# Hand-synchronised masked attention with residual and layer norm: split-precision scores, slot-planned auxiliary PSUM work, and a batch loop with first and last trips peeled

A Trainium2 kernel in raw Bass, reviewed for correctness before it was run.

## The reference

~~~python
import numpy as np
import jax
import jax.numpy as jnp
def _softmax(x, axis=-1):
    return jax.nn.softmax(x, axis=axis)
def _gelu(x):
    return jax.nn.gelu(x, approximate=True)
def _silu(x):
    return jax.nn.silu(x)
def _sigmoid(x):
    return jax.nn.sigmoid(x)
def _layernorm(x, axis=-1, eps=1e-05):
    m = jnp.mean(x, axis=axis, keepdims=True)
    v = jnp.var(x, axis=axis, keepdims=True)
    return (x - m) / jnp.sqrt(v + eps)
def _scatter_add(tgt, idx, src, axis=0):
    return tgt.at[idx].add(src)
def _segment_sum(src, seg, n):
    return jax.ops.segment_sum(src, seg, n)
kernel_name = 'mk_adj_resnorm_d1_adj_r2_4d28b4'
def setup_inputs(seed: int=0):
    np.random.seed(seed)
    _w = jnp.asarray
    def _rec_inputs():
        import jax
        import jax.numpy as jnp
        _gk = jax.random.key(seed)
        x = -0.0002928 + 1 * jax.random.normal(jax.random.fold_in(_gk, 1), (8, 1024, 256), jnp.float32)
        _a = jax.random.bernoulli(jax.random.fold_in(_gk, 2), 0.0078125, (8, 1024, 1024))
        adj = _a
        return (x, adj)
    x, adj = _rec_inputs()
    def _L0_gnn_setup():
        import jax, jax.numpy as jnp
        import numpy as np
        QUERY_DIM = 256
        HEADS = 4
        DIM_HEAD = 64
        INNER = HEADS * DIM_HEAD
        B, N = (4, 1024)
        key = jax.random.key(seed)
        ks = jax.random.split(key, 6)
        s = 1.0 / np.sqrt(QUERY_DIM)
        x = jax.random.normal(ks[0], (B, N, QUERY_DIM), dtype=jnp.float32)
        adjacency_mask = jax.random.randint(ks[1], (B, N, N), 0, 2) > 0
        Wq = jax.random.normal(ks[2], (QUERY_DIM, INNER), dtype=jnp.float32) * s
        Wk = jax.random.normal(ks[3], (QUERY_DIM, INNER), dtype=jnp.float32) * s
        Wv = jax.random.normal(ks[4], (QUERY_DIM, INNER), dtype=jnp.float32) * s
        Wo = jax.random.normal(ks[5], (INNER, QUERY_DIM), dtype=jnp.float32) * (1.0 / np.sqrt(INNER))
        bo = jnp.zeros((QUERY_DIM,), dtype=jnp.float32)
        return {'x': x, 'adjacency_mask': adjacency_mask, 'Wq': Wq, 'Wk': Wk, 'Wv': Wv, 'Wo': Wo, 'bo': bo}
    _L0_gnn_all = _L0_gnn_setup()
    _L0_gnn_in = {k: v for k, v in _L0_gnn_all.items() if k in ('Wq', 'Wk', 'Wv', 'Wo', 'bo')}
    del _L0_gnn_all
    return {'x': x, 'adj': adj, 'L0_gnn_Wq': _L0_gnn_in['Wq'], 'L0_gnn_Wk': _L0_gnn_in['Wk'], 'L0_gnn_Wv': _L0_gnn_in['Wv'], 'L0_gnn_Wo': _L0_gnn_in['Wo'], 'L0_gnn_bo': _L0_gnn_in['bo']}
def reference(x, adj, L0_gnn_Wq, L0_gnn_Wk, L0_gnn_Wv, L0_gnn_Wo, L0_gnn_bo):
    import jax
    import jax.numpy as jnp
    def _L0_gnn_ref(x, adjacency_mask, Wq, Wk, Wv, Wo, bo):
        import jax, jax.numpy as jnp
        import numpy as np
        QUERY_DIM = 256
        HEADS = 4
        DIM_HEAD = 64
        INNER = HEADS * DIM_HEAD
        B, N = (4, 1024)
        scale = DIM_HEAD ** (-0.5)
        def split_heads(t):
            b, n, _ = t.shape
            return t.reshape(b, n, HEADS, DIM_HEAD).transpose(0, 2, 1, 3)
        q = split_heads(x @ Wq)
        k = split_heads(x @ Wk)
        v = split_heads(x @ Wv)
        sim = jnp.einsum('bhid,bhjd->bhij', q, k) * scale
        neg = -jnp.finfo(sim.dtype).max
        sim = jnp.where(adjacency_mask[:, None, :, :], sim, neg)
        attn = jax.nn.softmax(sim, axis=-1)
        out = jnp.einsum('bhij,bhjd->bhid', attn, v)
        out = out.transpose(0, 2, 1, 3).reshape(x.shape[0], x.shape[1], INNER)
        return out @ Wo + bo
    x = _layernorm(x + _L0_gnn_ref(x, adj, L0_gnn_Wq, L0_gnn_Wk, L0_gnn_Wv, L0_gnn_Wo, L0_gnn_bo), axis=-1)
    return x
_drawn_inputs = setup_inputs
def setup_inputs(seed=0):
    import zlib
    import numpy as np
    out = dict(_drawn_inputs(seed))
    spreads = {'L0_gnn_bo': (0.0, 0.1)}
    factors = {}
    for name, (base, spread) in spreads.items():
        noise = np.random.default_rng([zlib.crc32(name.encode()), seed]).standard_normal(out[name].shape)
        drawn = base * np.exp(spread * noise) if base else spread * noise
        out[name] = jnp.asarray(drawn.astype(out[name].dtype))
    for name, factor in factors.items():
        out[name] = (out[name] * factor).astype(out[name].dtype)
    return out
~~~

## The kernel

A first version; none has passed the check yet.

The kernel computes four-head masked attention, output projection, residual add and layer norm for eight batches, with five engines coordinated only by counted semaphores. Q and K are split into float32r high and low parts. The row maximum is folded into the score matmul as an extra contraction row, and a mask of -2^100 makes rows without neighbours come out uniform. A per-slot plan interleaves projections, maxima, row sums and output projections of neighbouring steps through two shared PSUM banks. The six middle batches run in a hardware loop.

~~~python
from contextlib import ExitStack
import concourse.bass as bass
from concourse import mybir
F32 = mybir.dt.float32
F32R = mybir.dt.float32r
BF16 = mybir.dt.bfloat16
U8 = mybir.dt.uint8
ALU = mybir.AluOpType
ACT = mybir.ActivationFunctionType
AX_X = mybir.AxisListType.X
P = 128
HALF = 512
BIG = 2.0 ** 100
EPS = 1e-5
def slot_plan(pp):
    maxima = {1: [0], 2: [1], 3: [2], 4: [3, 4], 5: [5], 6: [6, 7]}
    plan = []
    for s in range(8):
        items = [("max", (i, h, f)) for i in maxima.get(s, []) for h in range(2) for f in range(2)]
        more = []
        if s == 3:
            more += [("l", 0), ("l", 1)]
        if s == 7:
            more += [("mt", 0), ("mt", 1)]
        more += [("prj", k) for k in {4: [0], 5: [1, 2], 6: [3]}.get(s, [])]
        if pp == 1:
            more += [("v", c) for c in {3: [0], 5: [1], 7: [2]}.get(s, [])]
        else:
            more += [("v", c) for c in {1: [3]}.get(s, [])]
            more += [("o", c) for c in {5: [0], 6: [1], 7: [2, 3]}.get(s, [])]
        if s == 7:
            items, more = more, []
        cuts = [[], [], [], []]
        for n, x in enumerate(items):
            cuts[n * 4 // max(len(items), 4)].append(x)
        for n, x in enumerate(more):
            cuts[4 - len(more) + n].append(x)
        plan.append(cuts)
    return plan
PLANS = [slot_plan(0), slot_plan(1)]
class AuxBanks:
    def __init__(self, banks):
        self.banks, self.n, self.reader = banks, 0, [None, None]
    def take(self, engine, reader):
        k = self.n % 2
        self.n += 1
        if self.reader[k] is not None:
            engine.wait_ge(*self.reader[k])
        self.reader[k] = reader
        return self.banks[k]
def masked_attention_residual_norm(nc, xt, x, adj, adjt, wq, wk, wv, wo, bo, out):
    B, N, D = x.shape
    H = 4
    DH = D // H
    PAIRS = H // 2
    T = N // P
    KT = D // P
    SCALE = DH ** -0.5
    RING = 4
    assert T == 8 and KT == 2 and DH == 64 and PAIRS == 2 and N == 2 * HALF
    xt_v = xt.rearrange("b (k p) n -> b p k n", p=P)
    x_v = x.rearrange("b (t p) d -> b p t d", p=P)
    out_v = out.rearrange("b (t p) d -> b p t d", p=P)
    adj_v = adj.rearrange("b (c t p) n -> b c p t n", p=P, t=2)
    adjt_v = adjt.rearrange("b (c t p) n -> b c p t n", p=P, t=2)
    w_v = [w.rearrange("(k p) n -> p k n", p=P) for w in (wq, wk, wv, wo)]
    with ExitStack() as ctx:
        def sb(name, shape, dt=F32):
            return ctx.enter_context(nc.sbuf_tensor(name, shape, dt))
        def psum(name, shape):
            return ctx.enter_context(nc.psum_tensor(name, shape, F32))
        def sem(name):
            return ctx.enter_context(nc.semaphore(name))
        w_sb = [sb(f"w{n}", [P, KT, D]) for n in ("q", "k", "v", "o")]
        bias_row = sb("bias_row", [P, D])
        ident = sb("ident", [P, P])
        ident0 = sb("ident0", [P, P])
        ones = sb("ones", [P, DH])
        eps = sb("eps", [P, 1])
        xt_sb = sb("xt_sb", [P, KT, N])
        adj_u8 = [sb(f"adj_u8_{i}", [P, 2, N], U8) for i in range(2)]
        mask_n = sb("mask_n", [P, T, N], BF16)
        mask_t = sb("mask_t", [P, T, N], BF16)
        q1 = [sb(f"q1_{i}", [P, 2, N], F32R) for i in range(2)]
        k1 = [sb(f"k1_{i}", [P, 2, N], F32R) for i in range(2)]
        q2 = [sb(f"q2_{i}", [P, 2, N], F32R) for i in range(2)]
        k2 = [sb(f"k2_{i}", [P, 2, N], F32R) for i in range(2)]
        hi = [sb("q_hi", [P, N], F32R), sb("k_hi", [P, N], F32R)]
        lo = [sb("q_lo", [P, N], F32R), sb("k_lo", [P, N], F32R)]
        v_sb = sb("v_sb", [P, T, D])
        probs = [sb(f"probs{i}", [P, 2, N]) for i in range(RING)]
        psums = sb("psums", [P, 2, N])
        ot = sb("ot", [P, PAIRS, N])
        rsum = sb("rsum", [P, N])
        y = sb("y", [P, T, D])
        mx = sb("mx", [P, T, 2, 2])
        m = sb("m", [P, T, 2])
        stats = sb("stats", [P, T, 6])
        mv = sb("mv", [P, T, 2])
        std = sb("std", [P, T])
        rstd = sb("rstd", [P, T])
        st = [psum(f"st{h}", [P, 2, HALF]) for h in range(2)]
        ot_ps = psum("ot_ps", [P, 2, HALF])
        aux = [psum(f"aux{i}", [P, HALF]) for i in range(2)]
        names = ("w_in bias_in xt_in adj_in0 adj_in1 x_in out_st op_in w_pool apart ident_set const_set sel_set "
                 "st_full pv_done max_full mt_full prj_full v_full l_full o_full "
                 "masked max_red m_done lo_done r_done n_done y_sum y_stat y_aggr y_rstd y_done "
                 "p_ready hi_done mrow_done v_ready ot_raw conv std_done sum_done xb_done")
        S = {n: sem(n) for n in names.split()}
        adj_in = [S["adj_in0"], S["adj_in1"]]
        def n_unit(s, j, h):
            return s * 16 + (2 * j + h + 1)
        def n_tile(s, j):
            return s * T + (j + 1)
        def n_max(s, i, h, f):
            return s * 32 + (4 * i + 2 * h + f + 1)
        def n_half(s, f):
            return s * 2 + (f + 1)
        def n_row(s, f):
            return s * 4 + (2 * f + 2)
        def n_prj(s, k):
            return s * 4 + (k + 1)
        def n_four(b, c):
            return b * 4 + (c + 1)
        def n_conv(b, c, transposed):
            return b * 8 + (4 * transposed + c + 1)
        def reader_of(kind, idx, b, pp):
            s = b * 2 + pp
            if kind == "max":
                return S["max_red"], n_max(s + 1, *idx)
            if kind == "mt":
                return S["mrow_done"], n_row(s + 1, idx)
            if kind == "prj":
                return S["lo_done"], n_prj(s + 2, idx)
            if kind == "v":
                return S["v_ready"], n_four(b + 1 if pp else b, idx)
            if kind == "l":
                return S["r_done"], n_half(s - 1, idx)
            return S["y_sum"], n_four(b - 1, idx)
        def present(kind, idx, b, pp, first, last):
            if kind in ("max", "mt"):
                return not (last and pp == 1)
            if kind == "prj":
                return not last
            if kind == "v":
                return not (last and pp == 1)
            if kind == "l":
                return not (first and pp == 0)
            return not first
        def drive(engine, body):
            body(0, True, False)
            with engine.Fori(1, B - 1) as b:
                body(b, False, False)
            body(B - 1, False, True)
        def wait_apart(engine, semaphore, value):
            engine.wait_ge(semaphore, value)
            if not isinstance(value, int):
                engine.sem_inc(S["apart"], 1)
        block = ctx.enter_context(nc.Block())
        @block.sync
        def _(sp):
            def load_adj(b, c, transposed):
                g = 4 * transposed + c
                if not (isinstance(b, int) and b == 0 and g < 2):
                    wait_apart(sp, S["conv"], b * 8 + (g - 1))
                src = (adjt_v if transposed else adj_v)[b, c]
                sp.dma_start(adj_u8[g % 2][:], src).then_inc(adj_in[g % 2], 16)
            def load_ops(s, par):
                sp.wait_ge(S["hi_done"], n_prj(s, 3))
                sp.wait_ge(S["lo_done"], n_prj(s, 3))
                if not isinstance(s, int) or s >= 2:
                    sp.wait_ge(S["st_full"], n_unit(s - 2, T - 1, 1))
                lohalf, hihalf = slice(0, DH), slice(DH, P)
                for src, dst in (
                    (hi[0][lohalf, :], q1[par][lohalf, 0]), (lo[0][lohalf, :], q1[par][hihalf, 0]),
                    (hi[1][lohalf, :], k1[par][lohalf, 0]), (hi[1][lohalf, :], k1[par][hihalf, 0]),
                    (lo[0][hihalf, :], q1[par][lohalf, 1]), (hi[0][hihalf, :], q1[par][hihalf, 1]),
                    (hi[1][hihalf, :], k1[par][lohalf, 1]), (hi[1][hihalf, :], k1[par][hihalf, 1]),
                    (hi[0][lohalf, :], q2[par][lohalf, 0]), (lo[1][lohalf, :], k2[par][lohalf, 0]),
                    (hi[0][hihalf, :], q2[par][hihalf, 1]), (lo[1][hihalf, :], k2[par][hihalf, 1]),
                ):
                    sp.dma_start(dst.bitcast(F32), src.bitcast(F32)).then_inc(S["op_in"], 16)
            def store(b):
                for f in range(2):
                    wait_apart(sp, S["y_done"], b * T + (T // 2) * (f + 1))
                    h = slice(f * T // 2, (f + 1) * T // 2)
                    sp.dma_start(out_v[b][:, h], y[:, h]).then_inc(S["out_st"], 16)
            def body(b, first, last):
                if not last:
                    wait_apart(sp, S["v_full"], n_four(b, 3))
                    sp.dma_start(xt_sb[:], xt_v[b + 1]).then_inc(S["xt_in"], 16)
                    for c in range(4):
                        load_adj(b + 1, c, False)
                load_ops_next = not last
                if load_ops_next:
                    load_ops(b * 2 + 2, 0)
                if not first:
                    store(b - 1)
                    wait_apart(sp, S["out_st"], b * 32)
                sp.dma_start(y[:], x_v[b]).then_inc(S["x_in"], 16)
                if not last:
                    for c in range(4):
                        load_adj(b + 1, c, True)
                    load_ops(b * 2 + 3, 1)
            sp.dma_start(xt_sb[:], xt_v[0]).then_inc(S["xt_in"], 16)
            for n in range(4):
                sp.dma_start(w_sb[n][:], w_v[n]).then_inc(S["w_in"], 16)
            sp.dma_start(bias_row[:], bo.rearrange("(a d) -> a d", a=1).to_broadcast([P, D])).then_inc(S["bias_in"], 16)
            for c in range(4):
                load_adj(0, c, False)
            load_ops(0, 0)
            for c in range(4):
                load_adj(0, c, True)
            load_ops(1, 1)
            drive(nc.sync, body)
            store(B - 1)
            sp.wait_ge(S["out_st"], B * 32)
        @block.tensor
        def _(pe):
            banks = AuxBanks(aux)
            def scores(s, pp, j, h):
                if h == 0 and j == 0:
                    pe.wait_ge(S["mrow_done"], n_row(s, 1))
                if not (isinstance(s, int) and s == 0 and j == 0):
                    pe.wait_ge(S["p_ready"], s * 16 + (2 * j + h - 1))
                js = slice(j * P, (j + 1) * P)
                for f in range(2):
                    fs = slice(f * HALF, (f + 1) * HALF)
                    nc.tensor.matmul(st[h][:, f], k1[pp][:, h, js], q1[pp][:, h, fs], start=True, stop=False)
                for f in range(2):
                    fs = slice(f * HALF, (f + 1) * HALF)
                    last = nc.tensor.matmul(st[h][:, f], k2[pp][:, h, js], q2[pp][:, h, fs], start=False, stop=True)
                last.then_inc(S["st_full"], 1)
            def attend(s, pp, j, f):
                if f == 0:
                    pe.wait_ge(S["p_ready"], n_unit(s, j, 1))
                    if j % 2 == 0 and pp == 0:
                        pe.wait_ge(S["v_ready"], s * 2 + (j // 2 + 1))
                    if j == 0 and not (isinstance(s, int) and s == 0):
                        pe.wait_ge(S["ot_raw"], n_half(s - 1, 1))
                fs = slice(f * HALF, (f + 1) * HALF)
                for h in range(2):
                    c = (pp * 2 + h) * DH
                    last = nc.tensor.matmul(ot_ps[h * DH:(h + 1) * DH, f], v_sb[:, j, c:c + DH],
                                            probs[j % RING][:, h, fs], start=(j == 0), stop=(j == T - 1))
                if f == 1:
                    last.then_inc(S["pv_done"], 1)
            def item(kind, idx, b, pp):
                s = b * 2 + pp
                bank = banks.take(pe, reader_of(kind, idx, b, pp))
                if kind == "max":
                    i, h, f = idx
                    par = (pp + 1) % 2
                    if i == 0 and h == 0 and f == 0:
                        pe.wait_ge(S["op_in"], s * 192 + 384)
                    nc.tensor.matmul(bank[:], q1[par][:, h, i * P:(i + 1) * P], k1[par][:, h, f * HALF:(f + 1) * HALF],
                                     start=True, stop=True).then_inc(S["max_full"], 1)
                elif kind == "mt":
                    if idx == 0:
                        pe.wait_ge(S["m_done"], s + 2)
                    for t in range(4):
                        last = nc.tensor.transpose(bank[0:2, t * P:(t + 1) * P], m[:, 4 * idx + t, :], ident[:])
                    last.then_inc(S["mt_full"], 1)
                elif kind == "prj":
                    which, f = idx // 2, idx % 2
                    par = pp
                    if idx == 0 and par == 0:
                        pe.wait_ge(S["xt_in"], b * 16 + 32)
                    for k in range(KT):
                        last = nc.tensor.matmul(bank[:], w_sb[which][:, k, par * P:(par + 1) * P],
                                                xt_sb[:, k, f * HALF:(f + 1) * HALF], start=(k == 0), stop=(k == KT - 1))
                    last.then_inc(S["prj_full"], 1)
                elif kind == "v":
                    for t in range(2):
                        j = 2 * idx + t
                        for k in range(KT):
                            last = nc.tensor.matmul(bank[:, t * D:(t + 1) * D], xt_sb[:, k, j * P:(j + 1) * P],
                                                    w_sb[2][:, k, :], start=(k == 0), stop=(k == KT - 1))
                    last.then_inc(S["v_full"], 1)
                elif kind == "l":
                    if idx == 0:
                        pe.wait_ge(S["sum_done"], (s - 1) * (T - 1) + (T - 1))
                    for h in range(2):
                        last = nc.tensor.matmul(bank[h * DH:(h + 1) * DH, :], ones[:], psums[:, h, idx * HALF:(idx + 1) * HALF],
                                                start=True, stop=True)
                    last.then_inc(S["l_full"], 1)
                else:
                    if idx == 0:
                        pe.wait_ge(S["n_done"], n_half(b * 2 - 1, 1))
                    for t in range(2):
                        i = 2 * idx + t
                        for k in range(KT):
                            last = nc.tensor.matmul(bank[:, t * D:(t + 1) * D], ot[:, k, i * P:(i + 1) * P],
                                                    w_sb[3][:, k, :], start=(k == 0), stop=(k == KT - 1))
                    last.then_inc(S["o_full"], 1)
            def body(b, first, last):
                for pp in range(2):
                    s = b * 2 + pp
                    for j in range(T):
                        groups = PLANS[pp][j]
                        for g in range(4):
                            if g < 2:
                                scores(s, pp, j, g)
                            elif j > 0:
                                attend(s, pp, j - 1, g - 2)
                            elif not (first and pp == 0):
                                attend(s - 1, 1 - pp, T - 1, g - 2)
                            for kind, idx in groups[g]:
                                if present(kind, idx, b, pp, first, last):
                                    item(kind, idx, b, pp)
            pe.wait_ge(S["w_in"], 64)
            pe.wait_ge(S["xt_in"], 16)
            pe.wait_ge(S["const_set"], 2)
            for k in range(4):
                item("prj", k, -1, 0)
            for c in range(3):
                item("v", c, -1, 1)
            for k in range(4):
                item("prj", k, -1, 1)
            for i in range(T):
                for h in range(2):
                    for f in range(2):
                        item("max", (i, h, f), -1, 1)
            for f in range(2):
                item("mt", f, -1, 1)
            pe.wait_ge(S["sel_set"], 8)
            drive(nc.tensor, body)
            attend(2 * B - 1, 1, T - 1, 0)
            attend(2 * B - 1, 1, T - 1, 1)
            for f in range(2):
                item("l", f, B, 0)
            for c in range(4):
                item("o", c, B, 0)
        @block.vector
        def _(dve):
            banks = AuxBanks(aux)
            banks.reader = [None, None]
            def bank_of():
                k = banks.n % 2
                banks.n += 1
                return aux[k]
            def mask(s, j, h):
                dve.wait_ge(S["st_full"], n_unit(s, j, h))
                nc.vector.tensor_tensor(out=st[h][:], in0=st[h][:],
                                        in1=mask_t[:, j, :].rearrange("p (a n) -> p a n", a=2),
                                        op=ALU.add).then_inc(S["masked"], 1)
            def norm(b, c):
                for t in range(2 * c, 2 * c + 2):
                    nc.vector.bn_stats(stats[:, t, :], y[:, t, :]).then_inc(S["y_stat"], 1)
            def finish(b):
                wait_apart(dve, S["y_stat"], b * T + T)
                for t in range(T):
                    nc.vector.bn_aggr(mv[:, t, :], stats[:, t, :]).then_inc(S["y_aggr"], 1)
                dve.wait_ge(S["std_done"], b + 1)
                nc.vector.reciprocal(rstd[:], std[:]).then_inc(S["y_rstd"], 1)
                dve.wait_ge(S["y_rstd"], b + 1)
                for t in range(T):
                    nc.vector.tensor_scalar(y[:, t, :], y[:, t, :], mv[:, t, 0:1], rstd[:, t:t + 1],
                                            ALU.subtract, ALU.mult).then_inc(S["y_done"], 1)
            def item(kind, idx, b, pp):
                s = b * 2 + pp
                bank = bank_of()
                if kind == "max":
                    i, h, f = idx
                    if h == 0 and f == 0 and i % 2 == 0:
                        dve.wait_ge(S["conv"], n_conv(b + pp, i // 2, False))
                    if i == 0 and h == 0 and f == 0 and not (isinstance(s, int) and s < 0):
                        dve.wait_ge(S["m_done"], s + 1)
                    wait_apart(dve, S["max_full"], n_max(s + 1, i, h, f))
                    nc.vector.tensor_tensor_reduce(
                        out=bank[:], in0=bank[:], in1=mask_n[:, i, f * HALF:(f + 1) * HALF], scale=1.0,
                        scalar=-3.0e38, op0=ALU.add, op1=ALU.max, accum_out=mx[:, i, h, f:f + 1]).then_inc(S["max_red"], 1)
                    if i == T - 1 and h == 1 and f == 1:
                        dve.wait_ge(S["max_red"], n_max(s + 1, i, h, f))
                        if not (isinstance(s, int) and s < 0):
                            dve.wait_ge(S["mt_full"], n_half(s, 1))
                        nc.vector.tensor_reduce(m[:], mx[:], AX_X, ALU.max).then_inc(S["m_done"], 1)
                elif kind == "prj":
                    which, f = idx // 2, idx % 2
                    fs = slice(f * HALF, (f + 1) * HALF)
                    if idx == 0 and not (isinstance(s, int) and s < -1):
                        dve.wait_ge(S["op_in"], s * 192 + 384)
                    dve.wait_ge(S["hi_done"], n_prj(s + 2, idx))
                    nc.vector.tensor_tensor(out=lo[which][:, fs], in0=bank[:], in1=hi[which][:, fs].bitcast(F32),
                                            op=ALU.subtract).then_inc(S["lo_done"], 1)
                elif kind == "l":
                    fs = slice(idx * HALF, (idx + 1) * HALF)
                    dve.wait_ge(S["l_full"], n_half(s - 1, idx))
                    if not (isinstance(s, int) and s - 1 == 0):
                        dve.wait_ge(S["n_done"], n_half(s - 2, idx))
                    nc.vector.reciprocal(rsum[:, fs], bank[:]).then_inc(S["r_done"], 1)
                    dve.wait_ge(S["r_done"], n_half(s - 1, idx))
                    dve.wait_ge(S["ot_raw"], n_half(s - 1, idx))
                    nc.vector.tensor_tensor(out=ot[:, 1 - pp, fs], in0=ot[:, 1 - pp, fs], in1=rsum[:, fs],
                                            op=ALU.mult).then_inc(S["n_done"], 1)
                elif kind == "o":
                    if idx == 0:
                        dve.wait_ge(S["xb_done"], b)
                    dve.wait_ge(S["o_full"], n_four(b - 1, idx))
                    ys = y[:, 2 * idx:2 * idx + 2, :]
                    nc.vector.tensor_tensor(out=ys, in0=bank[:].rearrange("p (t d) -> p t d", t=2), in1=ys,
                                            op=ALU.add).then_inc(S["y_sum"], 1)
                    dve.wait_ge(S["y_sum"], n_four(b - 1, idx))
                    norm(b - 1, idx)
                    if idx == 3:
                        finish(b - 1)
            def body(b, first, last):
                for pp in range(2):
                    s = b * 2 + pp
                    for j in range(T):
                        for g in range(4):
                            if g < 2:
                                if g == 0 and pp == 0 and j % 2 == 0:
                                    dve.wait_ge(S["conv"], n_conv(b, j // 2, True))
                                mask(s, j, g)
                            for kind, idx in PLANS[pp][j][g]:
                                if present(kind, idx, b, pp, first, last):
                                    item(kind, idx, b, pp)
            dve.wait_ge(S["ident_set"], 1)
            for par in range(2):
                nc.vector.memset(q2[par][DH:P, 0, :].bitcast(F32), 0.0).then_inc(S["sel_set"], 1)
                nc.vector.memset(q2[par][0:DH, 1, :].bitcast(F32), 0.0).then_inc(S["sel_set"], 1)
                nc.vector.tensor_copy(k2[par][DH:P, 0, :], ident[DH:P, DH:DH + 1].to_broadcast([DH, N])).then_inc(S["sel_set"], 1)
                nc.vector.tensor_copy(k2[par][0:DH, 1, :], ident[0:DH, 1:2].to_broadcast([DH, N])).then_inc(S["sel_set"], 1)
            for k in range(4):
                item("prj", k, -1, 0)
            for c in range(3):
                item("v", c, -1, 1)
            for k in range(4):
                item("prj", k, -1, 1)
            for i in range(T):
                for h in range(2):
                    for f in range(2):
                        item("max", (i, h, f), -1, 1)
            for f in range(2):
                item("mt", f, -1, 1)
            drive(nc.vector, body)
            for f in range(2):
                item("l", f, B, 0)
            for c in range(4):
                item("o", c, B, 0)
        @block.scalar
        def _(act):
            banks = AuxBanks(aux)
            def bank_of():
                k = banks.n % 2
                banks.n += 1
                return aux[k]
            def convert(b, c, transposed):
                g = 4 * transposed + c
                act.wait_ge(adj_in[g % 2], b * 64 + 16 * (g // 2 + 1))
                if not (isinstance(b, int) and b == 0):
                    if transposed:
                        act.wait_ge(S["masked"], n_unit(b * 2 - 1, 2 * c + 1, 1))
                    else:
                        act.wait_ge(S["max_red"], n_max(b * 2 - 1, 2 * c + 1, 1, 1))
                dst = (mask_t if transposed else mask_n)[:, 2 * c:2 * c + 2, :]
                nc.scalar.activation(dst, adj_u8[g % 2][:], ACT.Copy, bias=-BIG, scale=BIG).then_inc(S["conv"], 1)
            def exp(s, pp, j, h):
                if h == 0 and not (isinstance(s, int) and s == 0 and j < RING):
                    act.wait_ge(S["pv_done"], s * T + (j - RING + 1))
                    if j < RING:
                        act.wait_ge(S["sum_done"], s * (T - 1) + min(j - RING + T, T - 1) - (T - 1))
                    else:
                        act.wait_ge(S["sum_done"], s * (T - 1) + max(j - RING, 1))
                act.wait_ge(S["masked"], n_unit(s, j, h))
                nc.scalar.activation(probs[j % RING][:, h, :].rearrange("p (a n) -> p a n", a=2), st[h][:],
                                     ACT.Exp, scale=SCALE).then_inc(S["p_ready"], 1)
            def item(kind, idx, b, pp):
                s = b * 2 + pp
                bank = bank_of()
                if kind == "mt":
                    act.wait_ge(S["mt_full"], n_half(s + 1, idx))
                    if idx == 0 and isinstance(s, int) and s < 0:
                        act.wait_ge(S["sel_set"], 8)
                    par = (pp + 1) % 2
                    fs = slice(idx * HALF, (idx + 1) * HALF)
                    nc.scalar.mul(q2[par][DH:DH + 2, 0, fs], bank[0:2, :], -1.0).then_inc(S["mrow_done"], 1)
                    nc.scalar.mul(q2[par][0:2, 1, fs], bank[0:2, :], -1.0).then_inc(S["mrow_done"], 1)
                elif kind == "prj":
                    which, f = idx // 2, idx % 2
                    if idx == 0 and not (isinstance(s, int) and s < -1):
                        act.wait_ge(S["op_in"], s * 192 + 384)
                    act.wait_ge(S["prj_full"], n_prj(s + 2, idx))
                    nc.scalar.copy(hi[which][:, f * HALF:(f + 1) * HALF], bank[:]).then_inc(S["hi_done"], 1)
                elif kind == "v":
                    bb = b + 1 if pp else b
                    act.wait_ge(S["v_full"], n_four(bb, idx))
                    if not (isinstance(bb, int) and bb == 0):
                        act.wait_ge(S["pv_done"], n_tile(bb * 2 - 1, 2 * idx + 1))
                    nc.scalar.copy(v_sb[:, 2 * idx:2 * idx + 2, :], bank[:].rearrange("p (t d) -> p t d", t=2)).then_inc(S["v_ready"], 1)
            def deviation(b):
                act.wait_ge(S["y_aggr"], b * T + T)
                nc.scalar.activation(std[:], mv[:, :, 1], ACT.Sqrt, bias=eps[:, 0:1], scale=1.0).then_inc(S["std_done"], 1)
            def body(b, first, last):
                for pp in range(2):
                    s = b * 2 + pp
                    for j in range(T):
                        for g in range(4):
                            if g < 2:
                                exp(s, pp, j, g)
                            if g == 3 and j == 0 and not (first and pp == 0):
                                raw_step(b, pp, first)
                            for kind, idx in PLANS[pp][j][g]:
                                if present(kind, idx, b, pp, first, last):
                                    item(kind, idx, b, pp)
                        if not last:
                            if pp == 0 and j >= 4:
                                convert(b + 1, j - 4, False)
                            if pp == 1 and j % 2 == 1:
                                convert(b + 1, j // 2, True)
                        if pp == 0 and j == 7 and not first:
                            deviation(b - 1)
            def raw_step(b, pp, first):
                s = b * 2 + pp - 1
                q = 1 - pp
                act.wait_ge(S["pv_done"], n_tile(s, T - 1))
                if q == 0 and not first:
                    act.wait_ge(S["o_full"], b * 4)
                for f in range(2):
                    nc.scalar.copy(ot[:, q, f * HALF:(f + 1) * HALF], ot_ps[:, f]).then_inc(S["ot_raw"], 1)
            act.wait_ge(S["const_set"], 2)
            convert(0, 0, False)
            convert(0, 1, False)
            for k in range(4):
                item("prj", k, -1, 0)
            convert(0, 2, False)
            convert(0, 3, False)
            for c in range(3):
                item("v", c, -1, 1)
            for k in range(4):
                item("prj", k, -1, 1)
            for i in range(T * 4):
                bank_of()
            for c in range(4):
                convert(0, c, True)
            for f in range(2):
                item("mt", f, -1, 1)
            drive(nc.scalar, body)
            raw_step(B, 0, False)
            deviation(B - 1)
        @block.gpsimd
        def _(pool):
            nc.gpsimd.memset(ones[:], 1.0).then_inc(S["const_set"], 1)
            nc.gpsimd.memset(eps[:], EPS).then_inc(S["const_set"], 1)
            nc.gpsimd.memset(ident0[:], 1.0).then_inc(S["w_pool"], 1)
            pool.wait_ge(S["w_pool"], 1)
            nc.gpsimd.affine_select(out=ident[:], in_=ident0[:], compare_op=ALU.is_equal, fill=0.0, base=0,
                                    pattern=[[-1, P]], channel_multiplier=1).then_inc(S["ident_set"], 1)
            pool.wait_ge(S["bias_in"], 16)
            def body(b, first, last):
                for pp in range(2):
                    s = b * 2 + pp
                    for j in range(1, T):
                        pool.wait_ge(S["p_ready"], n_unit(s, j, 1))
                        if j == 1:
                            if not (first and pp == 0):
                                pool.wait_ge(S["l_full"], n_half(s - 1, 1))
                        else:
                            pool.wait_ge(S["sum_done"], s * (T - 1) + (j - 1))
                        in0 = probs[0] if j == 1 else psums
                        nc.gpsimd.tensor_tensor(out=psums[:], in0=in0[:], in1=probs[j % RING][:], op=ALU.add).then_inc(S["sum_done"], 1)
                    if pp == 1:
                        pool.wait_ge(S["x_in"], b * 16 + 16)
                        nc.gpsimd.tensor_tensor(out=y[:], in0=y[:], in1=bias_row[:].rearrange("p (a d) -> p a d", a=1).to_broadcast([P, T, D]),
                                                op=ALU.add).then_inc(S["xb_done"], 1)
            drive(nc.gpsimd, body)
_OUT = ((8, 1024, 256), "float32")
def kernel(x, adj, L0_gnn_Wq, L0_gnn_Wk, L0_gnn_Wv, L0_gnn_Wo, L0_gnn_bo):
    import numpy as _np
    import concourse.bacc as _bacc
    from concourse import mybir as _mybir
    from concourse.bass_utils import run_bass_kernel_spmd as _run
    nc = _bacc.Bacc("TRN2", target_bir_lowering=False, num_devices=1)
    x, adj = _np.asarray(x), _np.asarray(adj).view(_np.uint8)
    sent = {
        "xt": x.transpose(0, 2, 1), "x": x, "adj": adj, "adjt": adj.transpose(0, 2, 1),
        "wq": L0_gnn_Wq, "wk": L0_gnn_Wk, "wv": L0_gnn_Wv, "wo": L0_gnn_Wo, "bo": L0_gnn_bo,
    }
    arrays, args = {}, []
    for name, a in sent.items():
        a = _np.ascontiguousarray(a)
        arrays[f"in_{name}_dram"] = a
        args.append(nc.dram_tensor(f"in_{name}_dram", a.shape, _mybir.dt.from_np(a.dtype), kind="ExternalInput").ap())
    args.append(nc.dram_tensor("out_0_dram", _OUT[0], _mybir.dt.from_np(_np.dtype(_OUT[1])), kind="ExternalOutput").ap())
    masked_attention_residual_norm(nc, *args)
    r = _run(nc, [arrays], core_ids=[0])
    return r.results[0]["out_0_dram"]
~~~

## The check

The check is the build for the chip, then a run in the instruction-level simulator with its race detector on. The run must end, and the outputs must be finite and agree with the reference within bounds. The ways it can end:

A. it passes
B. a data race: two accesses to the same memory (SBUF, PSUM or DRAM) that nothing orders, a PSUM bank conflict among them
C. a semaphore race: a wait that different increments can meet, or an increment or clear that is not ordered with a wait and can change what the wait sees
D. deadlock or hang: instructions wait on each other for ever, whether the build finds the cycle, the simulator stops, or the run times out
E. NaN or inf turns up in an output or on the way
F. wrong values: finite, but they differ from the reference by more than the check allows
G. a read of memory that was never written or still holds another tile's data, or an access out of bounds
H. the build refuses the kernel: no space, an operand or instruction that the hardware rules do not allow, or a check of the builder such as low-precision accumulation
I. the chip stops the program with an error

## The review, before the run

**Space.** The SBUF tensors add up to about 207.6 KB per partition, against the roughly 208 KiB (212,992 bytes) that the Trainium skill's SBUF page calls usable. PSUM holds `st` 4 banks, `ot_ps` 2 and `aux` 2, exactly 8.

**Least trusted: `AuxBanks` across the loop.** `self.reader[k]` is Python state, but the middle body is traced once.
- Each body but the last ends with takes for `mt1` and `v2`. The next body starts with two `max` takes in slot 1.
- Inside the loop, those two takes wait on body 0's constants, `mrow_done` 12 and `v_ready` 7. Both are stale from trip 2 on.
- The first is covered: `scores` at j=0 waits `n_row(s, 1)`. The second is covered indirectly: `scores(s, 1, 1)` waits `p_ready` at s*16+2. ScalarE increments that after its `v2` copy, in FIFO order.
- After the loop, body 7 waits on expressions in the loop's `b`: `mrow_done` ≥ 8b+12 and `v_ready` ≥ 4b+7.
- With b=6 these are 60 and 31, which is right. If the value reads 7 after exit they are 68 and 35, against final totals of 64 and 32, and PE hangs. This rests on whether `Fori` yields a snapshot or the live counter.

**Bank parity.** The preamble takes 45 banks, body 0 takes 82 and a middle body 88. TensorE, VectorE and ScalarE walk the same plan, and ScalarE skips its 32 maxima with `bank_of()`. 82 and 88 are even, so parity holds around the back edge.

**Score banks.** The order is PE, `st_full`, VectorE mask, `masked`, ScalarE exp, `p_ready`, then PE again. `scores` waits s*16+2j+h-1, which is exactly the exp of the same `h` one tile earlier.

**Probability ring.** `exp` waits `pv_done` at s*8+j-3, the attend of four tiles back. Its `sum_done` bounds are s*7+max(j-4,1), or s*7+(j+4)-7 across a step. GpSimd's first sum waits `l_full` from slot 3, and exp needs that sum only at slot 4, so there is no cycle.

**Operands.** `op_in` rises 192 per step. The wait `s * 192 + 384` is the full total through step s+1, and the next loads cannot be issued until `hi`/`lo` passed that same wait. Overwriting `q1`/`k1` waits `st_full` of step s-2.

**Adjacency and masks.** Load g waits `conv` at 8b+g-1, the conversion two loads earlier in that buffer. `mask_n` is released by `max_red` and `mask_t` by `masked`, each at tile 2c+1.

**Values, output and normalisation.**
- `v_sb` is overwritten after `pv_done` of tile 2·idx+1 of the previous batch.
- `ot[:, 0]` waits `o_full` b*4. `ot_ps` restarts only after `ot_raw`.
- `y` is reloaded after `out_st` b*32; GpSimd adds the bias after `x_in`; VectorE waits `xb_done`.
- `mv` reaches `tensor_scalar` through `y_aggr` and `std_done`.

**Cross-engine waits at slot 7.** `finish` waits for `deviation`, which follows ScalarE's last exp, `mt` items and conversion of that slot. None of those needs `finish`, so the wait closes.

**PSUM written-bits.** The two heads in `ot_ps` start groups on partitions 0–63 and 64–127 of one bank. Per the Trainium skill's PSUM page, `first_mm` clears only the quadrants written, so neither group destroys the other. In the `v` and `o` banks the first group is finished before the second starts.

**Numerics.** A fully masked row gets m = -2^100, and PSUM then holds 2^100. The mask cancels it to 0 and every exp is 1, matching the reference's uniform softmax; about 2.7 such rows are expected. Other masked keys give exp of about -2^97, which is 0. Rounding m to float32r shifts a whole row and cancels.

**Uninitialised reads.** `q1` and `k1` are fully covered by DMA. The remaining halves of `q2` and `k2` come from the `sel_set` writes, awaited at 8 by PE and ScalarE.

**Build risks.** Register-valued waits before dynamic DMAs, `bn_aggr` and `tensor_tensor_reduce` are separated by `wait_apart`. Float32r tiles filled through `bitcast(F32)` could meet a builder check.

Every count closes except the loop-exit value, which is a real hang risk; the most likely single outcome is still a pass.

A 0.47, B 0.08, C 0.02, D 0.30, E 0.01, F 0.03, G 0.02, H 0.06, I 0.01

Forecast: A

## The result

The version passed the check.

## Why

The pass came from one run. No leave-out run and no earlier try is shown, so every slip below is reasoned from the code and not run.

**Auxiliary banks at the back edge.** `AuxBanks.reader` is Python state, so the traced loop body keeps body 0's constants for its first two takes: `mrow_done` 12 and `v_ready` 7.
- Both takes fall in slot 1. By then PE has passed `pe.wait_ge(S["mrow_done"], n_row(s, 1))`, which is exactly the total that the previous body's second `mt` item leaves.
- The `v` copy is covered by `scores` at j=1, which waits `p_ready` at s*16+1 and then s*16+2. ScalarE issues those exps after that copy.
- Had slot 0 held auxiliary takes in its first two groups, the second cover would be gone and a bank could be overwritten before it was read.

**Bank parity.** The take counts are 45, 82 and 88. TensorE counts real takes, while VectorE and ScalarE count with `bank_of()`. ScalarE's preamble skips 32 maxima with `for i in range(T * 4)`. The traced code fixes each take's bank, so an odd middle-body count would have put the last take of one trip and the first take of the next in the same bank.

**After the loop.** The last body still waits on expressions in the loop's `b`. Final totals are 64 for `mrow_done` and 32 for `v_ready`. The run ended, so those waits were met: 8b+12 ≤ 64 means `b` did not read 7. The run does not show whether the value was frozen or the register held 6 or less.

**Sync order.** `body` issues the four untransposed adjacency loads before `store(b - 1)`. ScalarE runs `convert(b + 1, j - 4, False)` before `deviation(b - 1)`, and `y_done` comes only after `deviation`. Putting the store first would close a cycle: store waits for `y_done`, which needs `deviation`, which sits behind a conversion whose load is behind the store.

**Probability ring.** For j ≥ 4, `exp` waits `sum_done` at s*7+max(j-4, 1). The maximum is needed because the first sum reads tiles 0 and 1 together. With plain j-4, tile 4 would wait only for s*7 and could overwrite tile 0 before GpSimd read it.

**Shared DMA semaphores.** `op_in` is awaited only at a full total, (s+2)*192. The next twelve copies wait for `hi_done` and `lo_done`, whose writers passed that same total. Later completions therefore cannot stand in for missing ones. The adjacency loads have one semaphore per buffer.

**Identity matrix.** PE never waits `ident_set`. It is ordered through `m_done`, which VectorE raises after its own `dve.wait_ge(S["ident_set"], 1)`.

**Unused operand rows.** `q2` and `k2` each have, for each head, a half that no DMA fills. The `sel_set` writes fill them, and PE waits for all 8. Without the zeros, the score matmul would read never-written rows, which is outcome G, even against a zero weight.

**Numerics.** The mask value is -2^100 or 0, exact in bf16. In a row with no neighbours m is -2^100, the score becomes 2^100, the mask returns it to 0, and every exp is 1. The maximum omits the `klo·qhi` term and is rounded to float32r. Either way the whole row shifts, and the row sum divides that out.

**Space.** About 207,620 of 212,992 bytes are used, if the skill's SBUF figure is the builder's limit. One more 8 KiB buffer would not fit.

The evidence does not settle whether `wait_apart` is needed, or how large the numerical margin is.

## On a chip

The simulator pass leaves open the real precision of float32r matmuls, about which nothing is shown. The Trainium skill's ScalarE page measures up to 165 ULP for exp and 58 for sqrt on the ranges tried. That the two heads can accumulate together in `ot_ps` rests on the skill's PSUM page, which measured the written-bits per quadrant on trn2.

## The review in hindsight

The forecast was right. What decided it was working the stale reader constants through: the review found that `AuxBanks` is frozen at trace time, then closed both waits with `n_row(s, 1)` and `p_ready`.

The 0.30 for a hang came mainly from the value of `b` after the loop. That was a fair doubt. Nothing in the printed code says what `Fori` yields, and the arithmetic (68 against 64, 35 against 32) showed exactly what a counter reading 7 would have done.

There were two thin spots. It found no cycle through `finish` and `deviation`, but did not mention that this depends on the sync engine issuing the adjacency loads ahead of `store`. It also did not ask what orders PE's use of `ident`, which is only indirect, through `m_done`.

## What to carry to other kernels

When Python bookkeeping produces waits inside a traced hardware loop, list which values are frozen from the code traced before the loop. For each, look for a wait that covers it on every later trip, directly or, as `p_ready` does here, on a later instruction of the engine that reads the bank; program order with no wait is not such a cover. Then do the same for code after the loop that still uses the loop variable, and compare each wait with the semaphore's final total. Where several DMAs share a semaphore, check that waits name full totals and that no later DMA can be issued before the wait is met; the Trainium skill's DMA page explains why a partial count proves nothing.
